# A change to a kernel

A Trainium2 kernel in raw Bass. Each change is traced through the code before it is run; then its result is given, and at the end why.

## The kernel

This version passes the check below. Lines that stand in the diff are not repeated here, as marked.

~~~python
import concourse.bass as bass
from concourse import mybir
from contextlib import ExitStack
def dlrm_tower(nc, dense_ctx, ids, tables, W_top1, b_top1, W_top2, b_top2, W_top3, y_out):
    f32, f32r, i32 = mybir.dt.float32, mybir.dt.float32r, mybir.dt.int32
    ALU = mybir.AluOpType
    ACT = mybir.ActivationFunctionType
    P = 128
    B, F = ids.shape
    D = tables[0].shape[1]
    CTX = dense_ctx.shape[1]
    H1, H2 = W_top2.shape
    NT = B // P
    QF = 4
    NQ = -(-F // QF)
# ... lines 16 to 34 stand in the diff
        return divmod(f, CI)
    def quad_features(q):
# ... lines 37 to 75 stand in the diff
        ident_zeroed = sem("ident_zeroed")
        ident_ready = sem("ident_ready")
        pads_ready = sem("pads_ready")
        rows_landed = [sem(f"rows_landed{i}") for i in range(RING)]
        w_landed = [sem(f"w_landed{i}") for i in range(STAGE // PER_DMA)]
        pairs_zeroed = sem("pairs_zeroed")
        pairs_loaded = sem("pairs_loaded")
        w_hi_ready = sem("w_hi_ready")
        w_lo_ready = sem("w_lo_ready")
        small_loaded = sem("small_loaded")
        transposed = sem("transposed")
        e_hi_ready = sem("e_hi_ready")
        e_lo_ready = sem("e_lo_ready")
        gram_done = sem("gram_done")
        e_used = sem("e_used")
        half_a_ready = sem("half_a_ready")
        y_sum_ready = sem("y_sum_ready")
        x_zeroed = sem("x_zeroed")
        x_act_moved = sem("x_act_moved")
        x_dve_moved = sem("x_dve_moved")
        x_hi_ready = sem("x_hi_ready")
        x_lo_ready = sem("x_lo_ready")
        wp_hi_ready = sem("wp_hi_ready")
        wp_lo_ready = sem("wp_lo_ready")
        h1_done = sem("h1_done")
        h1_ready = sem("h1_ready")
        h1_transposed = sem("h1_transposed")
# ... lines 103 to 128 stand in the diff
                yield w_pairs[ROWS * q + f + 1:ROWS * q + F, c, :], W_top1[pair_row(f):pair_row(f) + F - 1 - f, :]
            for q in range(4):
                f = 0
                while f < min(CI * (q + 1), F) - 1:
                    g0, g1 = max(CI * q, f + 1), min(CI * (q + 1), F)
                    c = place(g0)[1]
                    at = pair_row(f) + g0 - f - 1
                    if f + 1 < g0 and f + 2 < CI * q + 1:
                        step = pair_row(f + 1) - pair_row(f) - 1
                        src = W_top1[at:at + 2 * step, :].rearrange("(a c) n -> a c n", a=2)[:, 0:g1 - g0, :]
                        yield w_pairs[ROWS * q + f:ROWS * q + f + 2, c:c + g1 - g0, :], src
                        f += 2
                    else:
                        src = W_top1[at:at + g1 - g0, :].rearrange("(a c) n -> a c n", a=1)
                        yield w_pairs[ROWS * q + f:ROWS * q + f + 1, c:c + g1 - g0, :], src
                        f += 1
            yield w_pairs[CTX_AT:CTX_AT + CTX, CI - 1, :], W_top1[CTX0:CTX0 + CTX, :]
# ... lines 146 to 191 stand in the diff
            nc.gpsimd.memset(ident[:, :], 0.0).then_inc(ident_zeroed, 1)
            pool.wait_ge(ident_zeroed, 1)
            nc.gpsimd.affine_select(out=ident[:, :], in_=ident[:, :], compare_op=ALU.not_equal, fill=1.0,
                                    base=0, pattern=[[-1, P]], channel_multiplier=1).then_inc(ident_ready, 1)
            for k in range(NT * NQ):
                t, q = divmod(k, NQ)
                if k == 0:
                    pool.wait_ge(ids0_loaded, 16)
                if k == NQ:
                    pool.wait_ge(ids_loaded, 16)
                for f in quad_features(q):
                    n = t * F + f
                    if n >= RING:
                        old_t, old_f = divmod(n - RING, F)
                        pool.wait_ge(transposed, old_t * NQ + old_f // QF + 1)
                    nc.gpsimd.indirect_dma_start(
                        rows[:, n % RING, :], None, tables[f],
                        bass.IndirectOffsetOnAxis(ids_sb[:, t, f:f + 1], 0)).then_inc(rows_landed[n % RING], 16)
        @block.scalar
# ... lines 211 to 232 stand in the diff
                                                tp_ps[k % 2][0:CTX, QF - 1, :], ACT.Copy)
                last.then_inc(e_hi_ready, 1)
            def half_a(t, part):
                act.wait_ge(gram_done, GP * t + part + 1)
# ... lines 237 to 254 stand in the diff
            def split_x(t):
                act.wait_ge(x_act_moved, t + 1)
                act.wait_ge(x_dve_moved, t + 1)
# ... lines 258 to 345 stand in the diff
                                                   x_hi[CTX_AT:CTX_AT + CTX, CI - 1, :], ALU.subtract)
# ... lines 347 to 370 stand in the diff
                    dve.wait_ge(wp_hi_ready, c + 1)
                    nc.vector.tensor_tensor(wp[:, 1, c, :], w_pairs[:, c, :], wp[:, 0, c, :],
                                            ALU.subtract).then_inc(wp_lo_ready, 1)
# ... lines 374 to 466 stand in the diff
                    last = nc.tensor.transpose(tp_ps[k % 2][0:CTX, QF - 1, :], ctx_sb[:, t, :], ident[:, :])
                last.then_inc(transposed, 1)
            def embeddings_h1(t, q, first=0, end=QF):
                if q == 0 and first == 0 and t >= 2:
                    pe.wait_ge(h1_ready, 2 * (t - 1))
                pe.wait_ge(e_lo_ready, t * NQ + q + 1)
# ... lines 473 to 479 stand in the diff
                    if f == quad_features(q)[-1]:
                        last.then_inc(e_used, 1)
            def gram(t, part):
# ... lines 483 to 505 stand in the diff
                    out = h1_ps[t % 2][:, :]
# ... lines 507 to 606 stand in the diff
    import numpy as _np
    import concourse.bacc as _bacc
    from concourse import mybir as _mybir
    from concourse.bass_utils import run_bass_kernel_spmd as _run
    nc = _bacc.Bacc("TRN2", target_bir_lowering=False, num_devices=1, dynamic_dma_scratch_size=2048)
    arrays, aps = {}, {}
    for name in _INS:
        a = _np.ascontiguousarray(inputs[name])
        arrays[f"in_{name}"] = a
        aps[name] = nc.dram_tensor(f"in_{name}", a.shape, _mybir.dt.from_np(a.dtype), kind="ExternalInput").ap()
    y = nc.dram_tensor("out_y", (aps["ids"].shape[0], 1), _mybir.dt.from_np(_np.dtype("float32")),
                       kind="ExternalOutput").ap()
    dlrm_tower(nc, aps["dense_ctx"], aps["ids"], [aps[n] for n in _TABLES], aps["W_top1"], aps["b_top1"],
               aps["W_top2"], aps["b_top2"], aps["W_top3"], y)
    return _run(nc, [arrays], core_ids=[0]).results[0]["out_y"]
~~~

## The check

Each version is built for the chip and then run in the instruction-level simulator with its race detector on. The run must end, and the outputs must be finite and agree with the reference within bounds. A version can fail by a data race, a semaphore race, a deadlock, NaN or inf, wrong values, a read of memory that it has not written, or a refusal by the build. The simulator fills memory that was never written with NaN and refuses most reads of bytes that still belong to an earlier tile.

## Change 1, to the kernel above

~~~diff
--- before.py
+++ after.py
@@ -16,19 +16,23 @@
     RING = 14
     SPG = 4
     ROWS = P // SPG
-    FM = F + F % 2
     NG = P // SPG
     GP = 8
     PG = NG // GP
+    FM = F + F % 2
+    GM = SPG * FM
     GSTEP = 256
     CI = -(-(F + 1) // 4)
     CTX_AT = 3 * ROWS
-    STAGE = 10
     PER_DMA = 2
+    STAGE_A, STAGE_Y = 10, 6
+    STAGE = STAGE_A + STAGE_Y
     PAIR0 = F * D
     CTX0 = PAIR0 + F * (F - 1) // 2
     HC = H1 // P
-    assert B == NT * P and D == P and CTX < ROWS and H1 == 512 and P + H2 <= H1 and F == 4 * CI - 1 and F <= ROWS
+    MC = H2 // P
+    assert B == NT * P and D == P and CTX < ROWS and H1 == 512 and H2 == 256 and F == 4 * CI - 1 and F <= ROWS
+    assert STAGE_Y * H1 <= NG * GM
     def pair_row(f):
         return PAIR0 + f * (F - 1) - f * (f - 1) // 2
     def place(f):
@@ -37,39 +41,47 @@
         return range(QF * q, min(QF * q + QF, F))
     ctx = ExitStack()
     with ctx:
-        def sb(name, shape, dt):
-            return ctx.enter_context(nc.sbuf_tensor(name, shape, dt))
+        sizes = [("w_hi", F * H1), ("w_lo", F * H1), ("e", 2 * P * ROWS), ("wp", 2 * CI * H1), ("x", 2 * CI * P),
+                 ("y", NG * GM), ("stage_a", STAGE_A * H1), ("w2", HC * H2), ("rows", RING * D), ("ident", P),
+                 ("ids_sb", NT * F), ("ctx_sb", NT * CTX), ("b2", 8), ("w3", 8)]
+        home, end = {}, -(-nc.sbuf_base // 32) * 32
+        for name, n in sizes:
+            home[name] = end
+            end += -(-4 * n // 32) * 32
+        def sb(name, shape, dt, at=None):
+            return nc.alloc_sbuf_tensor_at(name, shape, dt, offset=home[name] if at is None else at)
         def sem(name):
             return ctx.enter_context(nc.semaphore(name))
         w_hi = sb("w_hi", [P, F, H1], f32r)
         w_lo = sb("w_lo", [P, F, H1], f32r)
-        w_pairs = sb("w_pairs", [P, CI, H1], f32)
-        e = sb("e", [P, 2, 2, P, ROWS], f32r)
-        wp = e[:, 0, :, :, :].rearrange("p h b f -> p h (b f)")[:, :, 0:CI * H1].rearrange(
-            "p h (c n) -> p h c n", n=H1)
-        x_hi = sb("x_hi", [P, CI, P], f32r)
-        x_lo = sb("x_lo", [P, CI, P], f32r)
+        e = sb("e", [P, 2, P, ROWS], f32r)
+        wp = sb("wp", [P, 2, CI, H1], f32r)
+        w_pairs = sb("w_pairs", [P, CI, H1], f32, at=home["wp"] + 4 * CI * H1)
+        x = sb("x", [P, 2, CI, P], f32r)
+        x_hi, x_lo = x[:, 0, :, :], x[:, 1, :, :]
+        y = sb("y", [P, NG * GM], f32)
+        y_groups = y[:, :].rearrange("p (g m) -> p g m", m=GM)
+        h1 = y[:, 0:H1]
+        stage_y = y[:, 0:STAGE_Y * H1].rearrange("p (s n) -> p s n", n=H1)
+        stage_a = sb("stage_a", [P, STAGE_A * H1], f32)
+        x_full = stage_a[:, 0:CI * P].rearrange("p (c b) -> p c b", c=CI)
+        h1T = stage_a[:, 2 * H1:3 * H1].rearrange("p (c b) -> p c b", c=HC)
+        h2T = stage_a[:, 3 * H1:3 * H1 + MC * P].rearrange("p (m b) -> p m b", m=MC)
+        y_row = stage_a[0:1, 4 * H1:4 * H1 + P]
+        stage_s = stage_a[:, :].rearrange("p (s n) -> p s n", n=H1)
+        w2 = sb("w2", [P, HC, H2], f32)
         rows = sb("rows", [P, RING, D], f32)
-        stage = sb("stage", [P, STAGE, H1], f32)
-        h1 = stage[:, 0, :]
-        h1T = stage[:, 0, :].rearrange("p (c b) -> p c b", c=HC)
-        w2 = stage[:, 1:3, :].rearrange("p a (c n) -> p (a c) n", n=H2)
-        y = stage[:, 3:10, :].rearrange("p a n -> p (a n)").rearrange("p (g m) -> p g m", m=SPG * FM)
-        x_first = stage[:, 0:2, :].rearrange("p a n -> p (a n)")[:, 0:CI * P].rearrange("p (c b) -> p c b", c=CI)
-        x_later = w_pairs[:, :, 0:P]
+        ident = sb("ident", [P, P], f32)
         ids_sb = sb("ids_sb", [P, NT, F], i32)
         ctx_sb = sb("ctx_sb", [P, NT, CTX], f32)
-        b2 = w_pairs[:, 0, P:P + H2]
-        w3 = w_pairs[:, 1, P:P + H2]
-        h2 = w_pairs[:, 2, P:P + H2]
-        products = w_pairs[:, 3, P:P + H2]
-        y_col = w_pairs[:, 4, P:P + 1]
-        ident = sb("ident", [P, P], f32)
+        b2 = sb("b2", [P, MC], f32)
+        w3 = sb("w3", [P, MC], f32)
         h1_ps = [ctx.enter_context(nc.psum_tensor(f"h1_ps{i}", [P, H1], f32)) for i in range(2)]
         tp_ps = [ctx.enter_context(nc.psum_tensor(f"tp_ps{i}", [P, QF, P], f32)) for i in range(2)]
         gram_ps = ctx.enter_context(nc.psum_tensor("gram_ps", [P, 4 * 512], f32))
-        h1T_ps = gram_ps[:, 0:1024].rearrange("p (h n) -> p h n", h=2)[:, :, 0:HC // 2 * P]
-        h2_ps = gram_ps[:, 1024:1024 + H2]
+        h1T_ps = [gram_ps[:, 512 * i:512 * i + HC // 2 * P] for i in range(2)]
+        h2T_ps = [gram_ps[:, 512 * m:512 * m + P] for m in range(MC)]
+        y_ps = gram_ps[0:1, 512 * MC:512 * MC + P]
         ids0_loaded = sem("ids0_loaded")
         ids_loaded = sem("ids_loaded")
         ctx_loaded = sem("ctx_loaded")
@@ -103,26 +115,30 @@
         h1T_dve_ready = sem("h1T_dve_ready")
         h1T_act_ready = sem("h1T_act_ready")
         h2_done = sem("h2_done")
-        h2_ready = sem("h2_ready")
+        h2_act_ready = sem("h2_act_ready")
+        h2_dve_ready = sem("h2_dve_ready")
+        y_done = sem("y_done")
         y_ready = sem("y_ready")
         y_stored = sem("y_stored")
-        def tile_e(part, t, f0, f1):
-            return e[:, min(t, 1), part, :, f0:f1].rearrange("p b f -> p f b")
+        def features(part, f0, f1):
+            return e[:, part, :, f0:f1].rearrange("p b f -> p f b")
+        def stage(c, n=1):
+            s = c % STAGE
+            return stage_s[:, s:s + n, :] if s < STAGE_A else stage_y[:, s - STAGE_A:s - STAGE_A + n, :]
         def w_sem(c):
             return w_landed[c % STAGE // PER_DMA]
         def w_count(c):
             return 16 * (c // STAGE + 1)
         def gram_view(part, b):
             banks = gram_ps[:, part % 2 * PG * GSTEP:(part % 2 + 1) * PG * GSTEP]
-            return banks.rearrange("p (g m) -> p g m", m=GSTEP)[:, :, b * SPG * FM:(b + 1) * SPG * FM]
-        def moves(t, half, s):
-            x = x_first if t == 0 else x_later
+            return banks.rearrange("p (g m) -> p g m", m=GSTEP)[:, :, b * GM:(b + 1) * GM]
+        def moves(half, s):
             gs = slice(half * NG // 2, (half + 1) * NG // 2)
             for q in range(4):
                 n = min(CI, F - CI * q)
-                to = x[ROWS * q:ROWS * q + F, 0:n, :].rearrange("p c (g s) -> p c g s", s=SPG)
+                to = x_full[ROWS * q:ROWS * q + F, 0:n, :].rearrange("p c (g s) -> p c g s", s=SPG)
                 at = s * FM + CI * q
-                yield to[:, :, gs, s], y[ROWS * s:ROWS * s + F, gs, at:at + n].rearrange("p g c -> p c g")
+                yield to[:, :, gs, s], y_groups[ROWS * s:ROWS * s + F, gs, at:at + n].rearrange("p g c -> p c g")
         def pair_weight_loads():
             for f in range(F - 1):
                 q, c = place(f)
@@ -146,46 +162,37 @@
             yield w_pairs[CTX_AT + CTX:CTX_AT + CTX + 1, CI - 1, :], b_top1.rearrange("(a n) -> a n", a=1)
         X_RUNS = [(P, 0, 3), (P, 3, CI - 1), (CTX_AT, CI - 1, CI)]
         NR = len(X_RUNS)
-        def run_of(t, x, run):
+        def run_of(part, run):
             partitions, c0, c1 = run
-            x = x if x is not None else x_first if t == 0 else x_later
-            return x[0:partitions, c0:c1, :]
+            return part[0:partitions, c0:c1, :]
         N_PAIR_LOADS = len(list(pair_weight_loads()))
         block = ctx.enter_context(nc.Block())
         @block.sync
         def _(sp):
             ids_v = ids.rearrange("(t p) f -> p t f", p=P)
             sp.dma_start(ids_sb[:, 0, :], ids_v[:, 0, :]).then_inc(ids0_loaded, 16)
-            pair_loads = list(pair_weight_loads())
-            n_pair_loads = len(pair_loads)
             for c in range(0, F, PER_DMA):
                 n = min(PER_DMA, F - c)
                 if c >= STAGE:
                     sp.wait_ge(w_lo_ready, c + n - STAGE)
-                elif c >= 4:
-                    sp.wait_ge(rows_landed[c - 4], 16)
-                sp.dma_start(stage[:, c % STAGE:c % STAGE + n, :],
+                if c >= 6:
+                    sp.wait_ge(rows_landed[(c - 6) % RING], 16 * ((c - 6) // RING + 1))
+                sp.dma_start(stage(c, n),
                              W_top1[c * D:(c + n) * D, :].rearrange("(c p) n -> p c n", p=P)).then_inc(w_sem(c), 16)
                 if c == 0:
                     sp.dma_start(ids_sb[:, 1:NT, :], ids_v[:, 1:NT, :]).then_inc(ids_loaded, 16)
                     sp.dma_start(ctx_sb[:, :, :], dense_ctx.rearrange("(t p) f -> p t f", p=P)).then_inc(ctx_loaded, 16)
-                if c >= STAGE - PER_DMA:
-                    if c == STAGE - PER_DMA:
-                        sp.wait_ge(pairs_zeroed, 1)
-                    for _ in range(3):
-                        dst, src = pair_loads.pop(0)
-                        sp.dma_start(dst, src).then_inc(pairs_loaded, 16)
-            for dst, src in pair_loads:
+            sp.wait_ge(pairs_zeroed, 1)
+            for dst, src in pair_weight_loads():
                 sp.dma_start(dst, src).then_inc(pairs_loaded, 16)
-            assert n_pair_loads == N_PAIR_LOADS
-            sp.wait_ge(x_lo_ready, NR)
-            sp.dma_start(w2, W_top2.rearrange("(c p) n -> p c n", p=P)).then_inc(small_loaded, 16)
-            sp.wait_ge(wp_lo_ready, CI)
-            sp.dma_start(b2, b_top2.rearrange("(a n) -> a n", a=1).broadcast_to([P, H2])).then_inc(small_loaded, 16)
-            sp.dma_start(w3, W_top3.rearrange("n o -> o n").broadcast_to([P, H2])).then_inc(small_loaded, 16)
+            sp.dma_start(w2[:, :, :], W_top2.rearrange("(c p) n -> p c n", p=P)).then_inc(small_loaded, 16)
+            sp.dma_start(b2[:, :], b_top2.rearrange("(m p) -> p m", p=P),
+                         allow_slow_non_contiguous=True).then_inc(small_loaded, 16)
+            sp.dma_start(w3[:, :], W_top3.rearrange("(m p) o -> p (m o)", p=P),
+                         allow_slow_non_contiguous=True).then_inc(small_loaded, 16)
             for t in range(NT):
                 sp.wait_ge(y_ready, t + 1)
-                sp.dma_start(y_out[t * P:(t + 1) * P, :], y_col).then_inc(y_stored, 16)
+                sp.dma_start(y_out[t * P:(t + 1) * P, :].rearrange("p o -> o p"), y_row).then_inc(y_stored, 16)
             sp.wait_ge(y_stored, 16 * NT)
         @block.gpsimd
         def _(pool):
@@ -211,22 +218,18 @@
         def _(act):
             def split_w(c):
                 act.wait_ge(w_sem(c), w_count(c))
-                nc.scalar.activation(w_hi[:, c, :], stage[:, c % STAGE, :], ACT.Copy).then_inc(w_hi_ready, 1)
+                nc.scalar.activation(w_hi[:, c, :], stage(c)[:, 0, :], ACT.Copy).then_inc(w_hi_ready, 1)
             def split_e(t, q):
                 k = t * NQ + q
                 fs = quad_features(q)
-                if t == 0:
-                    for c in fs:
-                        split_w(c)
-                if t >= 2:
-                    act.wait_ge(e_used, k - NQ + 1)
-                    if q == 0:
-                        act.wait_ge(gram_done, GP * t)
+                if q == 0 and t >= 1:
+                    act.wait_ge(e_used, NQ * t)
+                    act.wait_ge(gram_done, GP * t)
                 act.wait_ge(transposed, k + 1)
-                last = nc.scalar.activation(tile_e(0, t, fs[0], fs[-1] + 1), tp_ps[k % 2][:, 0:len(fs), :], ACT.Copy)
+                last = nc.scalar.activation(features(0, fs[0], fs[-1] + 1), tp_ps[k % 2][:, 0:len(fs), :], ACT.Copy)
                 if q == NQ - 1:
                     if t == 0:
-                        act.wait_ge(pads_ready, 7)
+                        act.wait_ge(pads_ready, 3)
                     else:
                         act.wait_ge(h1_done, t)
                     last = nc.scalar.activation(x_hi[CTX_AT:CTX_AT + CTX, CI - 1, :],
@@ -237,18 +240,16 @@
                 if part == 0 and t == 0:
                     act.wait_ge(w_lo_ready, F)
                 if part == 0 and t >= 1:
-                    act.wait_ge(x_dve_moved, t)
-                nc.scalar.activation(y[:, part * PG:(part + 1) * PG, :], gram_view(part, 0), ACT.Copy,
+                    act.wait_ge(h1_transposed, 2 * t)
+                nc.scalar.activation(y_groups[:, part * PG:(part + 1) * PG, :], gram_view(part, 0), ACT.Copy,
                                      scale=0.5).then_inc(half_a_ready, 1)
             def move_x(t, half, s):
                 act.wait_ge(y_sum_ready, GP * t + GP // 2 * (half + 1))
                 if t == 0:
                     act.wait_ge(x_zeroed, 1)
-                if t == 1:
-                    act.wait_ge(wp_lo_ready, CI)
-                if t >= 2:
+                if t >= 1:
                     act.wait_ge(x_lo_ready, NR * t)
-                for dst, src in moves(t, half, s):
+                for dst, src in moves(half, s):
                     last = nc.scalar.activation(dst, src, ACT.Copy)
                 if half == 1 and s == 1:
                     last.then_inc(x_act_moved, 1)
@@ -258,88 +259,77 @@
                 if t >= 1:
                     act.wait_ge(h1_done, t)
                 for run in X_RUNS:
-                    nc.scalar.activation(run_of(t, x_hi, run), run_of(t, None, run), ACT.Copy).then_inc(x_hi_ready, 1)
+                    nc.scalar.activation(run_of(x_hi, run), run_of(x_full, run), ACT.Copy).then_inc(x_hi_ready, 1)
             def split_wp():
-                act.wait_ge(gram_done, GP)
-                act.wait_ge(e_used, NQ)
                 act.wait_ge(pairs_loaded, 16 * N_PAIR_LOADS)
                 for c in range(CI):
                     nc.scalar.activation(wp[:, 0, c, :], w_pairs[:, c, :], ACT.Copy).then_inc(wp_hi_ready, 1)
             def relu_h1(t):
                 act.wait_ge(h1_done, t + 1)
-                if t == 0:
-                    act.wait_ge(w_lo_ready, F)
-                else:
-                    act.wait_ge(h2_done, t)
                 for half in range(2):
                     cols = slice(half * H1 // 2, (half + 1) * H1 // 2)
                     nc.scalar.activation(h1[:, cols], h1_ps[t % 2][:, cols], ACT.Relu).then_inc(h1_ready, 1)
             def copy_h1T(t):
                 act.wait_ge(h1_transposed, 2 * t + 2)
-                nc.scalar.activation(h1T[:, HC // 2:HC, :].rearrange("p c b -> p (c b)"), h1T_ps[:, 1, :],
+                nc.scalar.activation(h1T[:, HC // 2:HC, :].rearrange("p c b -> p (c b)"), h1T_ps[1],
                                      ACT.Copy).then_inc(h1T_act_ready, 1)
+            def relu_h2(t):
+                act.wait_ge(h2_done, MC * t + 1)
+                nc.scalar.activation(h2T[:, 0, :], h2T_ps[0], ACT.Relu, bias=b2[:, 0:1]).then_inc(h2_act_ready, 1)
             def sums(t, first, end):
                 for part in range(first, end):
                     half_a(t, part)
             for q in range(NQ):
+                for c in quad_features(q):
+                    split_w(c)
                 split_e(0, q)
-            sums(0, 0, 2)
-            split_e(1, 0)
-            sums(0, 2, 5)
-            split_e(1, 1)
-            move_x(0, 0, 0)
-            sums(0, 5, 6)
-            split_e(1, 2)
-            move_x(0, 0, 1)
-            sums(0, 6, 8)
-            split_e(1, 3)
-            move_x(0, 1, 0)
-            move_x(0, 1, 1)
-            split_x(0)
-            split_wp()
-            split_e(1, 4)
-            relu_h1(0)
-            split_e(1, 5)
-            copy_h1T(0)
-            split_e(1, 6)
             for t in range(1, NT):
-                sums(t, 0, 5)
-                move_x(t, 0, 0)
-                sums(t, 5, 6)
-                move_x(t, 0, 1)
-                sums(t, 6, 7)
-                if t + 1 < NT:
-                    split_e(t + 1, 0)
-                sums(t, 7, 8)
-                move_x(t, 1, 0)
-                move_x(t, 1, 1)
-                split_x(t)
-                if t + 1 < NT:
-                    split_e(t + 1, 1)
-                    split_e(t + 1, 2)
-                    relu_h1(t)
-                    split_e(t + 1, 3)
-                    copy_h1T(t)
-                    split_e(t + 1, 4)
-                    split_e(t + 1, 5)
-                    split_e(t + 1, 6)
-            relu_h1(NT - 1)
-            copy_h1T(NT - 1)
+                u = t - 1
+                sums(u, 0, GP)
+                split_e(t, 0)
+                if u >= 1:
+                    relu_h2(u - 1)
+                split_e(t, 1)
+                move_x(u, 0, 0)
+                move_x(u, 0, 1)
+                split_e(t, 2)
+                move_x(u, 1, 0)
+                move_x(u, 1, 1)
+                split_x(u)
+                split_e(t, 3)
+                if t == 1:
+                    split_wp()
+                split_e(t, 4)
+                relu_h1(u)
+                split_e(t, 5)
+                copy_h1T(u)
+                if t == NT - 1:
+                    relu_h2(u)
+                split_e(t, 6)
+            u = NT - 1
+            sums(u, 0, 5)
+            move_x(u, 0, 0)
+            sums(u, 5, 6)
+            move_x(u, 0, 1)
+            sums(u, 6, 8)
+            move_x(u, 1, 0)
+            move_x(u, 1, 1)
+            split_x(u)
+            relu_h1(u)
+            copy_h1T(u)
+            relu_h2(u)
         @block.vector
         def _(dve):
             def split_w(c):
                 dve.wait_ge(w_hi_ready, c + 1)
-                nc.vector.tensor_tensor(w_lo[:, c, :], stage[:, c % STAGE, :], w_hi[:, c, :],
+                nc.vector.tensor_tensor(w_lo[:, c, :], stage(c)[:, 0, :], w_hi[:, c, :],
                                         ALU.subtract).then_inc(w_lo_ready, 1)
             def split_e(t, q):
                 k = t * NQ + q
                 fs = quad_features(q)
-                if t == 0 and q >= 1:
-                    for c in fs:
-                        split_w(c)
                 dve.wait_ge(e_hi_ready, k + 1)
-                last = nc.vector.tensor_tensor(tile_e(1, t, fs[0], fs[-1] + 1), tp_ps[k % 2][:, 0:len(fs), :],
-                                               tile_e(0, t, fs[0], fs[-1] + 1), ALU.subtract)
+                last = nc.vector.tensor_tensor(features(1, fs[0], fs[-1] + 1), tp_ps[k % 2][:, 0:len(fs), :],
+                                               features(0, fs[0], fs[-1] + 1), ALU.subtract)
                 if q == NQ - 1:
                     last = nc.vector.tensor_tensor(x_lo[CTX_AT:CTX_AT + CTX, CI - 1, :],
                                                    tp_ps[k % 2][0:CTX, QF - 1, :],
@@ -347,24 +337,21 @@
                 last.then_inc(e_lo_ready, 1)
             def add_b(t, part):
                 dve.wait_ge(half_a_ready, GP * t + part + 1)
-                sums = y[:, part * PG:(part + 1) * PG, :]
+                sums = y_groups[:, part * PG:(part + 1) * PG, :]
                 nc.vector.tensor_tensor(sums, sums, gram_view(part, 1), ALU.add).then_inc(y_sum_ready, 1)
             def move_x(t, half, s):
                 dve.wait_ge(y_sum_ready, GP * t + GP // 2 * (half + 1))
-                if t == 0:
-                    dve.wait_ge(x_zeroed, 1)
-                if t == 1:
-                    dve.wait_ge(wp_lo_ready, CI)
-                if t >= 2:
+                dve.wait_ge(x_zeroed, 1)
+                if t >= 1:
                     dve.wait_ge(x_lo_ready, NR * t)
-                for dst, src in moves(t, half, s):
+                for dst, src in moves(half, s):
                     last = nc.vector.tensor_copy(dst, src)
                 if half == 1 and s == 3:
                     last.then_inc(x_dve_moved, 1)
             def split_x(t):
                 for i, run in enumerate(X_RUNS):
                     dve.wait_ge(x_hi_ready, NR * t + i + 1)
-                    nc.vector.tensor_tensor(run_of(t, x_lo, run), run_of(t, None, run), run_of(t, x_hi, run),
+                    nc.vector.tensor_tensor(run_of(x_lo, run), run_of(x_full, run), run_of(x_hi, run),
                                             ALU.subtract).then_inc(x_lo_ready, 1)
             def split_wp():
                 for c in range(CI):
@@ -374,93 +361,78 @@
             def copy_h1T(t):
                 dve.wait_ge(h1_transposed, 2 * t + 1)
                 nc.vector.tensor_copy(h1T[:, 0:HC // 2, :].rearrange("p c b -> p (c b)"),
-                                      h1T_ps[:, 0, :]).then_inc(h1T_dve_ready, 1)
-            def finish_y(t):
-                dve.wait_ge(h2_done, t + 1)
-                if t == 0:
-                    dve.wait_ge(small_loaded, 48)
-                nc.vector.tensor_tensor(h2, h2_ps, b2, ALU.add).then_inc(h2_ready, 1)
-                dve.wait_ge(h2_ready, t + 1)
+                                      h1T_ps[0]).then_inc(h1T_dve_ready, 1)
+            def relu_h2(t):
+                dve.wait_ge(h2_done, MC * t + 2)
+                nc.vector.tensor_scalar(h2T[:, 1, :], h2T_ps[1], b2[:, 1:2], 0.0, ALU.add,
+                                        ALU.max).then_inc(h2_dve_ready, 1)
+            def copy_y(t):
+                dve.wait_ge(y_done, t + 1)
                 if t >= 1:
                     dve.wait_ge(y_stored, 16 * t)
-                nc.vector.scalar_tensor_tensor(products, h2, 0.0, w3, ALU.max, ALU.mult,
-                                               accum_out=y_col).then_inc(y_ready, 1)
+                nc.vector.tensor_copy(y_row, y_ps).then_inc(y_ready, 1)
             def sums(t, first, end):
                 for part in range(first, end):
                     add_b(t, part)
-            def zero_unused():
-                for i in range(2):
-                    for part in range(2):
-                        nc.vector.memset(e[:, i, part, :, F:ROWS].bitcast(f32), 0.0).then_inc(pads_ready, 1)
-                for x in (x_hi, x_lo):
-                    nc.vector.memset(x[:, :, :].bitcast(f32), 0.0).then_inc(pads_ready, 1)
-                dve.wait_ge(pads_ready, 6)
-                nc.vector.memset(x_hi[CTX_AT:P, CI - 1, :].bitcast(f32), 1.0).then_inc(pads_ready, 1)
             nc.vector.memset(w_pairs[:, :, :], 0.0).then_inc(pairs_zeroed, 1)
-            for c in quad_features(0):
-                split_w(c)
-            zero_unused()
+            nc.vector.memset(x_hi[CTX_AT:P, CI - 1, :].bitcast(f32), 1.0).then_inc(pads_ready, 1)
+            nc.vector.memset(x_lo[CTX_AT:P, CI - 1, :].bitcast(f32), 0.0).then_inc(pads_ready, 1)
+            nc.vector.memset(e[:, :, :, F:ROWS].bitcast(f32), 0.0).then_inc(pads_ready, 1)
             for q in range(NQ):
+                for c in quad_features(q):
+                    split_w(c)
                 split_e(0, q)
             dve.wait_ge(w_lo_ready, F)
-            nc.vector.memset(x_first, 0.0).then_inc(x_zeroed, 1)
-            sums(0, 0, 2)
-            split_e(1, 0)
-            sums(0, 2, 5)
-            split_e(1, 1)
-            move_x(0, 0, 2)
-            sums(0, 5, 6)
-            split_e(1, 2)
-            move_x(0, 0, 3)
-            sums(0, 6, 8)
-            split_e(1, 3)
-            move_x(0, 1, 2)
-            move_x(0, 1, 3)
-            split_x(0)
-            split_wp()
-            split_e(1, 4)
-            split_e(1, 5)
-            copy_h1T(0)
-            split_e(1, 6)
+            nc.vector.memset(x_full, 0.0).then_inc(x_zeroed, 1)
             for t in range(1, NT):
+                u = t - 1
+                sums(u, 0, GP)
+                split_e(t, 0)
+                if u >= 1:
+                    relu_h2(u - 1)
+                split_e(t, 1)
+                if u >= 1:
+                    copy_y(u - 1)
+                move_x(u, 0, 2)
+                move_x(u, 0, 3)
+                split_e(t, 2)
+                move_x(u, 1, 2)
+                move_x(u, 1, 3)
+                split_x(u)
+                split_e(t, 3)
                 if t == 1:
-                    finish_y(0)
-                sums(t, 0, 5)
-                move_x(t, 0, 2)
-                sums(t, 5, 6)
-                move_x(t, 0, 3)
-                sums(t, 6, 7)
-                if t + 1 < NT:
-                    split_e(t + 1, 0)
-                sums(t, 7, 8)
-                move_x(t, 1, 2)
-                move_x(t, 1, 3)
-                split_x(t)
-                if t + 1 < NT:
-                    split_e(t + 1, 1)
-                    split_e(t + 1, 2)
-                    split_e(t + 1, 3)
-                    copy_h1T(t)
-                    split_e(t + 1, 4)
-                    finish_y(t)
-                    split_e(t + 1, 5)
-                    split_e(t + 1, 6)
-            copy_h1T(NT - 1)
-            finish_y(NT - 1)
+                    split_wp()
+                split_e(t, 4)
+                split_e(t, 5)
+                copy_h1T(u)
+                if t == NT - 1:
+                    relu_h2(u)
+                    copy_y(u)
+                split_e(t, 6)
+            u = NT - 1
+            sums(u, 0, 5)
+            move_x(u, 0, 2)
+            sums(u, 5, 6)
+            move_x(u, 0, 3)
+            sums(u, 6, 8)
+            move_x(u, 1, 2)
+            move_x(u, 1, 3)
+            split_x(u)
+            copy_h1T(u)
+            relu_h2(u)
+            copy_y(u)
         @block.tensor
         def _(pe):
-            def transposes(t, q, first=0, end=QF):
+            def transposes(t, q):
                 k = t * NQ + q
                 if k == 0:
                     pe.wait_ge(ident_ready, 1)
-                if k >= 2 and first == 0:
+                if k >= 2:
                     pe.wait_ge(e_lo_ready, k - 1)
-                for i, f in list(enumerate(quad_features(q)))[first:end]:
+                for i, f in enumerate(quad_features(q)):
                     n = t * F + f
                     pe.wait_ge(rows_landed[n % RING], 16 * (n // RING + 1))
                     last = nc.tensor.transpose(tp_ps[k % 2][:, i, :], rows[:, n % RING, :], ident[:, :])
-                if end < QF:
-                    return
                 if q == NQ - 1:
                     if t == 0:
                         pe.wait_ge(ctx_loaded, 16)
@@ -473,7 +445,7 @@
                 for f in quad_features(q)[first:end]:
                     if t == 0:
                         pe.wait_ge(w_lo_ready, f + 1)
-                    out, hi, lo = h1_ps[t % 2][:, :], tile_e(0, t, f, f + 1)[:, 0, :], tile_e(1, t, f, f + 1)[:, 0, :]
+                    out, hi, lo = h1_ps[t % 2][:, :], features(0, f, f + 1)[:, 0, :], features(1, f, f + 1)[:, 0, :]
                     nc.tensor.matmul(out, hi, w_hi[:, f, :], start=f == 0, stop=False)
                     nc.tensor.matmul(out, hi, w_lo[:, f, :], start=False, stop=False)
                     last = nc.tensor.matmul(out, lo, w_hi[:, f, :], start=False, stop=False)
@@ -483,23 +455,28 @@
                 if part == 0:
                     pe.wait_ge(e_lo_ready, (t + 1) * NQ)
                     if t == 0:
-                        pe.wait_ge(pads_ready, 7)
-                if part == 1 and t >= 1:
-                    pe.wait_ge(h2_ready, t)
+                        pe.wait_ge(pads_ready, 3)
+                    if t >= 1:
+                        pe.wait_ge(h1T_dve_ready, t)
+                        pe.wait_ge(h1T_act_ready, t)
+                    if t == NT - 1:
+                        pe.wait_ge(y_ready, t)
+                    elif t >= 2:
+                        pe.wait_ge(y_ready, t - 1)
                 if part >= 2:
                     pe.wait_ge(y_sum_ready, GP * t + part - 1)
                 for g in range(PG):
                     b = SPG * (part * PG + g)
                     at = (part % 2 * PG + g) * GSTEP
-                    pair = e[:, min(t, 1), :, b:b + SPG, :]
-                    last = nc.tensor.matmul(gram_ps[:, at:at + 2 * SPG * FM],
+                    pair = e[:, :, b:b + SPG, :]
+                    last = nc.tensor.matmul(gram_ps[:, at:at + 2 * GM],
                                             pair[:, 0, :, :].rearrange("p s f -> p (s f)"),
                                             pair[:, :, :, 0:FM], start=True, stop=True)
                 last.then_inc(gram_done, 1)
-            def pairs_h1(t):
-                for c in range(CI):
-                    for i, (_, first, _) in enumerate(X_RUNS):
-                        if c == first:
+            def pairs_h1(t, first=0, end=CI):
+                for c in range(first, end):
+                    for i, (_, start, _) in enumerate(X_RUNS):
+                        if c == start:
                             pe.wait_ge(x_lo_ready, NR * t + i + 1)
                     if t == 0:
                         pe.wait_ge(wp_lo_ready, c + 1)
@@ -507,100 +484,93 @@
                     nc.tensor.matmul(out, x_hi[:, c, :], wp[:, 0, c, :], start=False, stop=False)
                     nc.tensor.matmul(out, x_hi[:, c, :], wp[:, 1, c, :], start=False, stop=False)
                     last = nc.tensor.matmul(out, x_lo[:, c, :], wp[:, 0, c, :], start=False, stop=c == CI - 1)
-                last.then_inc(h1_done, 1)
+                if end == CI:
+                    last.then_inc(h1_done, 1)
             def transpose_h1(t):
                 for half in range(2):
                     pe.wait_ge(h1_ready, 2 * t + half + 1)
                     for i in range(HC // 2):
                         c = half * HC // 2 + i
-                        last = nc.tensor.transpose(h1T_ps[:, half, i * P:(i + 1) * P], h1[:, c * P:(c + 1) * P],
+                        last = nc.tensor.transpose(h1T_ps[half][:, i * P:(i + 1) * P], h1[:, c * P:(c + 1) * P],
                                                    ident[:, :])
                     last.then_inc(h1_transposed, 1)
             def layer2(t):
                 if t == 0:
                     pe.wait_ge(small_loaded, 48)
-                for c in range(HC):
-                    if c == 0:
-                        pe.wait_ge(h1T_dve_ready, t + 1)
-                    if c == HC // 2:
-                        pe.wait_ge(h1T_act_ready, t + 1)
-                    last = nc.tensor.matmul(h2_ps, h1T[:, c, :], w2[:, c, :], start=c == 0, stop=c == HC - 1)
-                last.then_inc(h2_done, 1)
-            def grams(t, f):
+                for m in range(MC):
+                    for c in range(HC):
+                        if m == 0 and c == 0:
+                            pe.wait_ge(h1T_dve_ready, t + 1)
+                        if m == 0 and c == HC // 2:
+                            pe.wait_ge(h1T_act_ready, t + 1)
+                        if t + 2 < NT and c == 0:
+                            pe.wait_ge(y_sum_ready, GP * (t + 2) - 1)
+                        last = nc.tensor.matmul(h2T_ps[m], w2[:, c, m * P:(m + 1) * P], h1T[:, c, :],
+                                                start=c == 0, stop=c == HC - 1)
+                    last.then_inc(h2_done, 1)
+            def layer3(t):
+                if t + 2 < NT:
+                    pe.wait_ge(y_sum_ready, GP * (t + 2))
+                pe.wait_ge(h2_act_ready, t + 1)
+                nc.tensor.matmul(y_ps, w3[:, 0:1], h2T[:, 0, :], start=True, stop=False)
+                pe.wait_ge(h2_dve_ready, t + 1)
+                nc.tensor.matmul(y_ps, w3[:, 1:2], h2T[:, 1, :], start=False, stop=True).then_inc(y_done, 1)
+            def grams(t):
                 gram(t, 0)
-                for part in range(1, GP):
-                    embeddings_h1(t, f // QF, f % QF, f % QF + 1)
-                    f += 1
-                    if part == 6 and t + 1 < NT:
-                        transposes(t + 1, 0)
-                    gram(t, part)
-                for f in range(f, F):
-                    embeddings_h1(t, f // QF, f % QF, f % QF + 1)
+                gram(t, 1)
+                embeddings_h1(t, 6, 0, 1)
+                gram(t, 2)
+                embeddings_h1(t, 6, 1, 2)
+                gram(t, 3)
+                embeddings_h1(t, 6, 2)
+                gram(t, 4)
                 if t + 1 < NT:
-                    transposes(t + 1, 1)
-                    embeddings_h1(t + 1, 0)
-                    transposes(t + 1, 2)
+                    transposes(t + 1, 0)
+                gram(t, 5)
+                gram(t, 6)
+                gram(t, 7)
             transposes(0, 0)
-            for q in range(NQ - 1):
-                if q < 3:
-                    transposes(0, q + 1)
-                    embeddings_h1(0, q)
+            for q in range(1, NQ):
+                transposes(0, q)
+                embeddings_h1(0, q - 1)
+            for t in range(1, NT):
+                u = t - 1
+                grams(u)
+                if u >= 1:
+                    layer2(u - 1)
+                transposes(t, 1)
+                embeddings_h1(t, 0)
+                if u >= 1:
+                    layer3(u - 1)
+                transposes(t, 2)
+                embeddings_h1(t, 1)
+                transposes(t, 3)
+                embeddings_h1(t, 2)
+                if t >= 2:
+                    pairs_h1(u, 0, 3)
+                transposes(t, 4)
+                embeddings_h1(t, 3)
+                if t == 1:
+                    pairs_h1(u, 0, 3)
                 else:
-                    transposes(0, q + 1, 0, 2)
-                    embeddings_h1(0, q, 0, 1)
-                    transposes(0, q + 1, 2, 3)
-                    embeddings_h1(0, q, 1, 2)
-                    transposes(0, q + 1, 3)
-                    embeddings_h1(0, q, 2)
-            gram(0, 0)
-            gram(0, 1)
-            embeddings_h1(0, 6, 0, 1)
-            transposes(1, 0)
-            gram(0, 2)
-            embeddings_h1(0, 6, 1, 2)
-            gram(0, 3)
-            embeddings_h1(0, 6, 2)
-            gram(0, 4)
-            transposes(1, 1)
-            embeddings_h1(1, 0, 0, 2)
-            gram(0, 5)
-            embeddings_h1(1, 0, 2)
-            gram(0, 6)
-            transposes(1, 2)
-            embeddings_h1(1, 1, 0, 2)
-            gram(0, 7)
-            embeddings_h1(1, 1, 2)
-            embeddings_h1(1, 2, 0, 1)
-            transposes(1, 3)
-            embeddings_h1(1, 2, 1)
-            embeddings_h1(1, 3, 0, 3)
-            transposes(1, 4)
-            embeddings_h1(1, 3, 3)
-            pairs_h1(0)
-            transposes(1, 5)
-            embeddings_h1(1, 4, 0, 1)
-            transpose_h1(0)
-            transposes(1, 6)
-            embeddings_h1(1, 4, 1, 2)
-            layer2(0)
-            grams(1, 18)
-            for t in range(2, NT):
-                pairs_h1(t - 1)
-                embeddings_h1(t, 1, 0, 2)
-                transposes(t, 3)
-                transpose_h1(t - 1)
-                embeddings_h1(t, 1, 2)
-                transposes(t, 4)
-                layer2(t - 1)
+                    pairs_h1(u, 3)
                 transposes(t, 5)
-                embeddings_h1(t, 2, 0, 2)
+                if t == 1:
+                    pairs_h1(u, 3)
+                embeddings_h1(t, 4)
+                transpose_h1(u)
+                if t == NT - 1:
+                    layer2(u)
                 transposes(t, 6)
-                embeddings_h1(t, 2, 2)
-                embeddings_h1(t, 3, 0, QF if t + 1 < NT else 1)
-                grams(t, 16 if t + 1 < NT else 13)
-            pairs_h1(NT - 1)
-            transpose_h1(NT - 1)
-            layer2(NT - 1)
+                embeddings_h1(t, 5)
+                if t == NT - 1:
+                    layer3(u)
+            u = NT - 1
+            grams(u)
+            pairs_h1(u)
+            transpose_h1(u)
+            layer2(u)
+            layer3(u)
 _TABLES = [f"tbl_{f}" for f in range(27)]
 _INS = ["dense_ctx", "ids"] + _TABLES + ["W_top1", "b_top1", "W_top2", "b_top2", "W_top3"]
 def kernel(**inputs):
~~~

### Trace

1. Hunks in order.
- Constants: `GM`, `STAGE_A, STAGE_Y = 10, 6`, `STAGE` = 16, `MC`.
- Allocation: hand-placed `alloc_sbuf_tensor_at`; `e` single-buffered; `wp` separate; `w_pairs` aliases `wp[:, 1]`; `h1`, `stage_y` in `y`; `x_full`, `h1T`, `h2T`, `y_row` in `stage_a`; new PSUM views in `gram_ps`.
- Semaphores `h2_act_ready`, `h2_dve_ready`, `y_done`; helpers `features`, `stage`, `moves`.
- Sync: new gather wait, pair loads later, `b2`/`w3` as columns, store from `y_row`.
- Scalar: waits of `split_e`, `half_a`, `move_x`, `split_wp`, `relu_h1`; new `relu_h2`; schedule.
- Vector: `relu_h2`, `copy_y` replace `finish_y`; fewer memsets; schedule.
- Tensor: `gram` waits, `pairs_h1` ranges, transposed `layer2`, `layer3`, schedule.

2. Numbers. F=27, NQ=7, CI=7, FM=28, GM=112, NG=32, PG=4, HC=4, MC=2. NT comes from the input and is not printed. Bank views: `gram_view` even parts use banks 0-1, odd parts banks 2-3. `h1T_ps` uses banks 0 and 1, `h2T_ps` banks 0 and 1, `y_ps` bank 2.

3. Space per partition, in bytes: w_hi+w_lo 110592, e 32768, wp 28672, x 7168, y 14336, stage_a 20480, w2 4096, rows 7168, ident 512, b2+w3 64. Sum 225856. With the 2048 scratch, 227904 of 229376, leaving 1472. `ids_sb` and `ctx_sb` take 4·NT·(27+CTX) with CTX<32: at most 232·NT. The old layout sums to 110592+14336+65536+7168+7168+20480+512 = 225792 plus the same two, so growth is 64 bytes plus rounding. The fit holds on printed values for small NT; `nc.sbuf_base` is not printed.

4. Weight staging. Slots 0-9 lie in `stage_a`, 10-15 in `stage_y`; pairs never straddle slot 10. c=16 waits `w_lo_ready` ≥ 2, c=26 (n=1, slot 10) waits ≥ 11. Both close the overwrite. The gather wait at c=20 is `rows_landed[0]` ≥ 32, gather n=14, which needs `transposed` ≥ 1. At c=26 it is gather n=20, old feature 6, `transposed` ≥ 2. Both depend only on quads 0-1, so no cycle forms. The next increment of `rows_landed[0]` to 48 comes after tile 0 weights, hence after this wait.

5. Does the in-place `wp` split collide? `wp[:, 1, c]` is the same bytes as `w_pairs[:, c]`. The vector subtract reads and writes identical bytes and waits `wp_hi_ready` ≥ c+1, after the scalar read. `wp[:, 0]` is no longer in `e`, so the dropped `gram_done`, `e_used` waits guarded nothing that remains.

6. Removed memset of `x_hi`, `x_lo`. `pairs_h1` reads all 128 partitions for c=0..6. Runs write c 0..5 fully and c=6 on partitions 0..95; partitions 96..127 of c=6 get the two new memsets, then the context rows after `pads_ready` ≥ 3. `x_full` is zeroed after `w_lo_ready` ≥ F; it spans columns 0..895, clear of `h1T` (1024..1535), `h2T` (1536..1791), `y_row` (2048..). Every read byte has a writer.

7. Single `e`. Scalar `split_e(t, 0)` waits `e_used` ≥ 7t and `gram_done` ≥ 8t, which cover all tensor reads of tile t-1. In `grams(u)` the transposes(t,0) wait `e_lo_ready` ≥ 7t-1, already met, and gram 5-7 follow without needing `split_e(t,0)`. No deadlock there.

8. `h1` inside `y`. `half_a(t,0)` waits `h1_transposed` ≥ 2t before overwriting. `relu_h1(u)` waits `h1_done` u+1, which follows `x_lo_ready`, `x_hi_ready` and both moved semaphores, so all `y` readers are finished.

9. `h1T` overwrite, since `relu_h1` lost `h2_done`. `layer2(u-1)` precedes `transpose_h1(u)` on the tensor queue. The Trainium skill, page "PSUM — Partial Sum Buffer", states that matmuls start and complete in program order, so `h1_transposed` covers those reads.

10. Banks 0-1 in a middle trip. `layer2(u-1)` follows `grams(u)` and waits `y_sum_ready` ≥ 8(u+1)-1: part 6 of tile u is added. `transpose_h1(u)` then writes banks 0-1; `layer3(u-1)` earlier waited both `h2_*_ready`. `gram(t,0)` waits both `h1T_*_ready` ≥ t. `layer3(u-1)` writes bank 2 after `y_sum_ready` ≥ 8(u+1); `gram(t,·)` waits `y_ready` ≥ t-1, the last `copy_y`. Ordered.

11. Last loop trip, t=NT-1, u=NT-2. The tensor order is `transpose_h1(u)`, `layer2(u)`. The transpose puts chunks 0,1 in bank 0 columns 0..255, and chunks 2,3 in bank 1. Vector copies bank 0, scalar copies bank 1. `layer2` m=0, c=0 waits `h1T_dve_ready` before writing bank 0; c=2 waits `h1T_act_ready`, before m=1 writes bank 1. Then scalar reads bank 0 while the tensor engine writes bank 1, and vector reads bank 1. Different banks, no collision. The epilogue repeats this order.

12. Order check of that trip. Tensor: layer2(u), transposes(t,6), embeddings(t,5), layer3(u). Vector: `copy_h1T(u)`, `relu_h2(u)`, `copy_y(u)`, `split_e(t,6)`. `copy_y(u)` waits `y_done` u+1, from `layer3(u)`. Before it, transposes(t,6) needs `e_lo_ready` ≥ 7t+5 and embeddings(t,5) needs ≥ 7t+6; vector `split_e(t,5)` precedes `copy_h1T`, giving 7t+6. `layer3` needs scalar `relu_h2(u)`, placed before its `split_e(t,6)`. Nothing waits in a circle.

13. Middle trip progress. Scalar `relu_h2(u-1)` follows `split_e(t,0)`; `layer2(u-1)` needs vector sums, done first. Vector `copy_y(u-1)` follows `split_e(t,1)`; `layer3(u-1)` needs only transposes(t,1), embeddings(t,0) and vector `relu_h2`, all earlier. `pairs_h1(u,0,3)` needs `split_x(u)`, after `split_e(t,2)`, whose transposes are issued earlier. At t=1 it needs `split_wp`, after `split_e(1,3)`; transposes(1,4) waits `e_lo_ready` ≥ 10 and embeddings(1,3) ≥ 11, both before `split_wp`. `relu_h1(u)` sits after `split_e(t,4)`, and `pairs_h1(u,3)` precedes embeddings(t,4). Context rows at q=6 wait `h1_done` ≥ t.

14. `h2T` overwrite: `relu_h2(t)` waits `h2_done` from `layer2(t)`, issued after `layer3(t-1)` in every trip. `y_ps` overwrite in the last trip: `layer3(NT-2)` against `copy_y(NT-3)`, and bank 2 against add_b part 7. Vector runs both before `relu_h2(NT-2)`. The first `layer3` matmul, with `start=True`, waits only `h2_act_ready`; that follows `h2_done`, after `layer2`'s wait on `h1T_dve_ready`, whose copy comes later on the vector queue. In the epilogue `gram` waits `y_ready` ≥ NT-1, and `transpose_h1` follows all sums through `h1_done`.

15. New operands. `b2`, `w3` reads follow `small_loaded` ≥ 48 through `h2_done`. `(m p) -> p m` matches output partition p of chunk m. `layer2` takes `w2` as [K=128, M=128] and `h1T` as moving, fp32. The biased Relu and `tensor_scalar` each read one PSUM input. `y_row` reuse waits `y_stored` ≥ 16t.

16. No fault was traced to an access, a wait or a value. The riskiest new access is the `start=True` write of `y_ps` in bank 2 in the last trip, closed by `pe.wait_ge(h1T_dve_ready, t + 1)` in `layer2`. The tight space total is the remaining doubt. The forecast is a pass.

Verdict before the run: it passes the check (chance of passing: 66 in 100).

### Result

The version passed the check. It also gave the right result on a Trainium2 chip.

## Why change 1 passed

A near version read memory that it had not written, or went out of bounds:

~~~text
RuntimeError: Attempt to read data for sbuf tensor x_full_55 (id: 12) accessed memory that's potentially conflicting with
  - x_54 (line 53, 
~~~

From that version to this one (the hunks that bear on the fault; 8 others are left out):

~~~diff
--- before.py
+++ after.py
@@ -61,12 +60,14 @@
         x = sb("x", [P, 2, CI, P], f32r)
         x_hi, x_lo = x[:, 0, :, :], x[:, 1, :, :]
-        x_full = sb("x_full", [P, CI, P], f32, at=home["x"] + 4 * CI * P)
         y = sb("y", [P, NG * GM], f32)
         y_groups = y[:, :].rearrange("p (g m) -> p g m", m=GM)
         h1 = y[:, 0:H1]
-        stage_a = sb("stage_a", [P, STAGE_A, H1], f32)
         stage_y = y[:, 0:STAGE_Y * H1].rearrange("p (s n) -> p s n", n=H1)
-        h1T = sb("h1T", [P, HC, P], f32)
-        h2T = sb("h2T", [P, MC, P], f32)
+        stage_a = sb("stage_a", [P, STAGE_A * H1], f32)
+        x_full = stage_a[:, 0:CI * P].rearrange("p (c b) -> p c b", c=CI)
+        h1T = stage_a[:, 2 * H1:3 * H1].rearrange("p (c b) -> p c b", c=HC)
+        h2T = stage_a[:, 3 * H1:3 * H1 + MC * P].rearrange("p (m b) -> p m b", m=MC)
+        y_row = stage_a[0:1, 4 * H1:4 * H1 + P]
+        stage_s = stage_a[:, :].rearrange("p (s n) -> p s n", n=H1)
         w2 = sb("w2", [P, HC, H2], f32)
         rows = sb("rows", [P, RING, D], f32)
@@ -103,4 +103,5 @@
         half_a_ready = sem("half_a_ready")
         y_sum_ready = sem("y_sum_ready")
+        x_zeroed = sem("x_zeroed")
         x_act_moved = sem("x_act_moved")
         x_dve_moved = sem("x_dve_moved")
@@ -246,7 +247,7 @@
                 act.wait_ge(y_sum_ready, GP * t + GP // 2 * (half + 1))
                 if t == 0:
-                    act.wait_ge(pads_ready, 3)
+                    act.wait_ge(x_zeroed, 1)
                 if t >= 1:
-                    act.wait_ge(h1_done, t)
+                    act.wait_ge(x_lo_ready, NR * t)
                 for dst, src in moves(half, s):
                     last = nc.scalar.activation(dst, src, ACT.Copy)
@@ -339,6 +342,7 @@
             def move_x(t, half, s):
                 dve.wait_ge(y_sum_ready, GP * t + GP // 2 * (half + 1))
+                dve.wait_ge(x_zeroed, 1)
                 if t >= 1:
-                    dve.wait_ge(h1_done, t)
+                    dve.wait_ge(x_lo_ready, NR * t)
                 for dst, src in moves(half, s):
                     last = nc.vector.tensor_copy(dst, src)
@@ -367,17 +371,18 @@
                 if t >= 1:
                     dve.wait_ge(y_stored, 16 * t)
-                nc.vector.tensor_copy(y_row[0:1, :], y_ps).then_inc(y_ready, 1)
+                nc.vector.tensor_copy(y_row, y_ps).then_inc(y_ready, 1)
             def sums(t, first, end):
                 for part in range(first, end):
                     add_b(t, part)
             nc.vector.memset(w_pairs[:, :, :], 0.0).then_inc(pairs_zeroed, 1)
-            nc.vector.memset(x[:, :, :, :].bitcast(f32), 0.0).then_inc(pads_ready, 1)
+            nc.vector.memset(x_hi[CTX_AT:P, CI - 1, :].bitcast(f32), 1.0).then_inc(pads_ready, 1)
+            nc.vector.memset(x_lo[CTX_AT:P, CI - 1, :].bitcast(f32), 0.0).then_inc(pads_ready, 1)
             nc.vector.memset(e[:, :, :, F:ROWS].bitcast(f32), 0.0).then_inc(pads_ready, 1)
-            dve.wait_ge(pads_ready, 2)
-            nc.vector.memset(x_hi[CTX_AT:P, CI - 1, :].bitcast(f32), 1.0).then_inc(pads_ready, 1)
             for q in range(NQ):
                 for c in quad_features(q):
                     split_w(c)
                 split_e(0, q)
+            dve.wait_ge(w_lo_ready, F)
+            nc.vector.memset(x_full, 0.0).then_inc(x_zeroed, 1)
             for t in range(1, NT):
                 u = t - 1
~~~

The kernel places tensors by hand, so two names can cover the same bytes. The message reports a read of `x_full` in conflict with `x`, which fits the rule of the check: most reads through one SBUF tensor are refused when those bytes still belong to another.

The near version declared `x_full = sb("x_full", [P, CI, P], f32, at=home["x"] + 4 * CI * P)`, on top of `x_lo`. It zeroed those bytes through `memset(x[:, :, :, :].bitcast(f32), 0.0)`, under the name `x`. `moves` fills only rows `ROWS * q:ROWS * q + F`, 27 of each 32, while `split_x` reads whole runs of `x_full`. The gap rows still belonged to `x`, hence "x_full_55 ... conflicting with x_54". The message names the tensors, not the instruction; the first `split_x` copy is the likely reader.

The passing version makes `x_full` a view, `stage_a[:, 0:CI * P]`, so no second name exists. `memset(x_full, 0.0).then_inc(x_zeroed, 1)`, after `dve.wait_ge(w_lo_ready, F)`, clears the staged weights from the gap rows, and both `move_x` wait on `x_zeroed`.

One alias remains, `w_pairs` over `wp[:, 1]`. By the code, `w_pairs` is zeroed and loaded under its own name before its reads, and `wp[:, 1, c]` is written under `wp` before the matmuls read it. The near version on a chip: not run.

The trace in hindsight. Step 6 bears on it: it found the `x_full` memset behind `w_lo_ready` ≥ F and a writer for each byte read, but without asking under which name each byte was written; what decided it is that `x_full` is a view of `stage_a`, so no second name exists. The last sentence of step 4 is false: gather n=28, which raises `rows_landed[0]` to 48, waits only `transposed` ≥ 4, and `transposes(0, 3)` depends on the weights of features 0 to 7 alone, so that gather can land before the wait at c=20. This is harmless, because the wait is for ≥ 32 and gather n=28 is issued only after gather n=14 has landed. The word "only" in step 13 is also wrong: `layer3(u-1)` waits `h2_act_ready` and `y_sum_ready` ≥ 8(u+1) as well, and neither depends on `copy_y(u-1)`. Step 5 closed the `w_pairs` alias on ordering alone, without asking under which name each byte was written, the rule that stopped the near version. Step 3 rested on unprinted NT, CTX and `nc.sbuf_base`; the build settles that space doubt. Steps 7, 12 and 13 are settled by the run ending. Step 14 leaned on vector queue order for `add_b` part 7 and `copy_y(NT-3)` without a skill page stating completion order; the race detector raised nothing and the chip run was right.

To carry over. When a change places a second SBUF tensor at a hand-given offset over another, check that every byte read under a name was last written under that same name, padding rows included. A view of one tensor with its own memset meets this; zeroing through the other name does not.
